# A change to a kernel

A Trainium2 kernel in Tile. Each change is traced through the code before it is run; then its result is given, and at the end why.

## The inputs

From the reference program:

~~~python
kernel_name = 'mk_xattn_seq_d1_seqx_r2_ee4a18'
_drawn_inputs = setup_inputs
def setup_inputs(seed: int=0):
    np.random.seed(seed)
    _w = jnp.asarray
    def _rec_inputs():
        import jax
        import jax.numpy as jnp
        _rk = jax.random.key(seed)
        x = 7.22e-05 + 1 * jax.random.normal(jax.random.fold_in(_rk, 1), (32, 512, 512), jnp.float32)
        _lenS = 512 - jax.random.randint(jax.random.fold_in(_rk, 7), (32,), 0, max(1, 512 // 4) + 1, jnp.int32)
        _lenS2 = 77 - jax.random.randint(jax.random.fold_in(_rk, 8), (32,), 0, max(1, 77 // 4) + 1, jnp.int32)
        _ctx_1024P = jax.random.normal(jax.random.fold_in(_rk, 11), (32, 16, 512), jnp.float32)
        _ctx_1024c = jax.random.dirichlet(jax.random.fold_in(_rk, 511), 0.3 * jnp.ones((16,), jnp.float32), (32, 77))
        _ctx_1024t = jnp.einsum('bsk,bkd->bsd', _ctx_1024c, _ctx_1024P)
        _ctx_1024t = _ctx_1024t * jax.lax.rsqrt(jnp.mean(jnp.square(_ctx_1024t)) + 1e-12) * 0.953939
        ctx_1024 = 4.13588e-05 + 0.999923 * (_ctx_1024t + 0.3 * jax.random.normal(jax.random.fold_in(_rk, 611), (32, 77, 512), jnp.float32))
        return (x, ctx_1024)
    x, ctx_1024 = _rec_inputs()
    def _L0_xattn_setup():
        import jax, jax.numpy as jnp
        import numpy as np
        EPS = 1e-06
        ROPE_BASE = 10000.0
        def rmsnorm(x, w):
            return x * jax.lax.rsqrt(jnp.mean(x * x, axis=-1, keepdims=True) + EPS) * w
        def rope(t, offset, head_dim):
            T = t.shape[1]
            half = head_dim // 2
            inv_freq = 1.0 / ROPE_BASE ** (jnp.arange(0, half, dtype=jnp.float32) / half)
            pos = jnp.arange(T, dtype=jnp.float32) + offset
            ang = pos[:, None] * inv_freq[None, :]
            cos = jnp.concatenate([jnp.cos(ang), jnp.cos(ang)], axis=-1)[None, :, None, :]
            sin = jnp.concatenate([jnp.sin(ang), jnp.sin(ang)], axis=-1)[None, :, None, :]
            t1, t2 = (t[..., :half], t[..., half:])
            rot = jnp.concatenate([-t2, t1], axis=-1)
            return t * cos + rot * sin
        key = jax.random.key(seed)
        ks = jax.random.split(key, 6)
        B, Td, Te, d = (4, 1024, 1024, 512)
        s = 1.0 / np.sqrt(d)
        return {'x': jax.random.normal(ks[0], (B, Td, d), jnp.float32), 'encoder_out': jax.random.normal(ks[1], (B, Te, d), jnp.float32), 'norm_w': jnp.ones((d,), jnp.float32), 'Wq': jax.random.normal(ks[2], (d, d), jnp.float32) * s, 'Wkv': jax.random.normal(ks[3], (2 * d, d), jnp.float32) * s, 'Wo': jax.random.normal(ks[4], (d, d), jnp.float32) * s, 'decoder_offset': 0}
    _L0_xattn_all = _L0_xattn_setup()
    _L0_xattn_in = {k: v for k, v in _L0_xattn_all.items() if k in ('norm_w', 'Wq', 'Wkv', 'Wo')}
    del _L0_xattn_all
    return {'x': x, 'ctx_1024': ctx_1024, 'L0_xattn_norm_w': _L0_xattn_in['norm_w'], 'L0_xattn_Wq': _L0_xattn_in['Wq'], 'L0_xattn_Wkv': _L0_xattn_in['Wkv'], 'L0_xattn_Wo': _L0_xattn_in['Wo']}
def setup_inputs(seed=0):
    import zlib
    import numpy as np
    out = dict(_drawn_inputs(seed))
    spreads = {'L0_xattn_norm_w': (1.0, 0.2)}
    factors = {}
    for name, (base, spread) in spreads.items():
        noise = np.random.default_rng([zlib.crc32(name.encode()), seed]).standard_normal(out[name].shape)
        drawn = base * np.exp(spread * noise) if base else spread * noise
        out[name] = jnp.asarray(drawn.astype(out[name].dtype))
    for name, factor in factors.items():
        out[name] = (out[name] * factor).astype(out[name].dtype)
    return out
~~~

## The kernel

This version passes the check below.

~~~python
from contextlib import ExitStack
import concourse.bass as bass
import concourse.tile as tile
from concourse import bass_isa, mybir
from concourse._compat import with_exitstack
from concourse.masks import make_identity
F16 = mybir.dt.float16
F32 = mybir.dt.float32
F32R = mybir.dt.float32r
AF = mybir.ActivationFunctionType
ALU = mybir.AluOpType
AX = mybir.AxisListType
PSUM = bass.MemoryType.PSUM
DRAM = bass.MemoryType.DRAM
B, T, D, NK, H, HD = 32, 512, 512, 77, 16, 32
P = 128
NC = D // P
NT = T // P
KP = 78
GB = 6
GROUPS = [(b0, min(GB, B - b0)) for b0 in range(0, B, GB)]
EPS = 1e-6
P_SCALE = 2.0 ** 15
V_SCALE = 2.0 ** 14
SWAP_HALVES = [(i + HD // 2) % HD for i in range(HD)]
@with_exitstack
def xattn_kernel(ctx: ExitStack, tc: tile.TileContext, xT, ctxT, nw, wqT, wkT, wvT, woT,
                 cosq, sinq, cosk, sink, outT):
    nc = tc.nc
    const = ctx.enter_context(tc.tile_pool(name="const", bufs=1))
    dram = ctx.enter_context(tc.tile_pool(name="dram", bufs=1, space=DRAM))
    xp = ctx.enter_context(tc.tile_pool(name="xp", bufs=1))
    ident = const.tile([P, P], F32, name="ident")
    make_identity(nc, ident)
    ones = const.tile([P, 1], F32, name="ones")
    nc.gpsimd.memset(ones, 1.0)
    mhalf = const.tile([P, NT], F32, name="mhalf")
    nc.gpsimd.memset(mhalf, -0.5)
    nw_sb = const.tile([P, NC], F32, name="nw_sb")
    nc.sync.dma_start(nw_sb, nw)
    cq = const.tile([P, T], F32, name="cq")
    sq_ = const.tile([P, T], F32, name="sq_")
    ck = const.tile([P, NK], F32, name="ck")
    sk = const.tile([P, NK], F32, name="sk")
    vinv = const.tile([P, len(GROUPS)], F32, name="vinv")
    wq_h = const.tile([P, NC, D], F32R, name="wq_h")
    wq_l = const.tile([P, NC, D], F32R, name="wq_l")
    wo_h = const.tile([P, NC, D], F32R, name="wo_h")
    wo_l = const.tile([P, NC, D], F32R, name="wo_l")
    kd = dram.tile([P, B, NC, 2 * KP], F32, name="kd")
    vd = dram.tile([B * NK, 2, D], F16, name="vd")
    def split(dst_h, dst_l, src):
        nc.scalar.copy(dst_h, src)
        nc.vector.tensor_tensor(dst_l, src, dst_h, ALU.subtract)
    with tc.tile_pool(name="kvw", bufs=1) as kvw, \
            tc.tile_pool(name="kvs", bufs=2) as kvs, \
            tc.tile_pool(name="kvp", bufs=4, space=PSUM) as kvp:
        wk_h = kvw.tile([P, NC, D], F32R, name="wk_h")
        wk_l = kvw.tile([P, NC, D], F32R, name="wk_l")
        wv_h = kvw.tile([P, NC, D], F32R, name="wv_h")
        wv_l = kvw.tile([P, NC, D], F32R, name="wv_l")
        def load_weight(w, dst_h, dst_l, scaled=False):
            raw = kvs.tile([P, NC, D], F32, name="raw", tag="raw")
            nc.sync.dma_start(raw, w.rearrange("(c p) d -> p c d", p=P))
            for c in range(NC):
                if scaled:
                    nc.vector.tensor_scalar(raw[:, c, :], raw[:, c, :], nw_sb[:, c : c + 1], None, ALU.mult)
                split(dst_h[:, c, :], dst_l[:, c, :], raw[:, c, :])
        def load_ctx(b0, n):
            nt = n * NK
            w = -(-nt // P) * P
            raw = kvs.tile([P, NC, 4 * P], F32, name="craw", tag="craw")
            c_h = kvs.tile([P, NC, 4 * P], F32R, name="c_h", tag="c_h")
            c_l = kvs.tile([P, NC, 4 * P], F32R, name="c_l", tag="c_l")
            nc.sync.dma_start(raw[:, :, :w], ctxT.rearrange("(c p) t -> p c t", p=P)[:, :, b0 * NK : b0 * NK + w])
            for c in range(NC):
                split(c_h[:, c, :w], c_l[:, c, :w], raw[:, c, :w])
            return c_h, c_l
        load_weight(wvT, wv_h, wv_l)
        first = load_ctx(*GROUPS[0])
        load_weight(wkT, wk_h, wk_l)
        nc.sync.dma_start(ck, cosk)
        nc.sync.dma_start(sk, sink)
        nc.sync.dma_start(cq, cosq)
        nc.sync.dma_start(sq_, sinq)
        for gi, (b0, n) in enumerate(GROUPS):
            nt = n * NK
            c_h, c_l = first if gi == 0 else load_ctx(b0, n)
            ntile = -(-nt // P)
            va = kvs.tile([P, 4, D], F32, name="va", tag="va")
            vmax = kvs.tile([P, 4], F32, name="vmax", tag="vmax")
            nc.gpsimd.memset(vmax, 0.0)
            for t in range(ntile):
                rows = min(P, nt - t * P)
                pv = kvp.tile([P, D], F32, name="pv", tag="acc")
                n_mm = 0
                for lh, rh in ((c_h, wv_h), (c_h, wv_l), (c_l, wv_h)):
                    for c in range(NC):
                        nc.tensor.matmul(pv, lh[:, c, t * P : (t + 1) * P], rh[:, c, :],
                                         start=n_mm == 0, stop=n_mm == 3 * NC - 1)
                        n_mm += 1
                nc.scalar.copy(va[:rows, t, :], pv[:rows])
                nc.vector.tensor_reduce(vmax[:rows, t : t + 1], pv[:rows], AX.X, ALU.max, apply_absolute_value=True)
            gm = kvs.tile([P, 1], F32, name="gm", tag="gm")
            nc.vector.tensor_reduce(gm, vmax, AX.X, ALU.max)
            ga = kvs.tile([P, 1], F32, name="ga", tag="ga")
            nc.gpsimd.partition_all_reduce(ga, gm, P, bass_isa.ReduceOp.max)
            nc.vector.tensor_scalar(ga, ga, 1e-30, None, ALU.max)
            vs = kvs.tile([P, 1], F32, name="vs", tag="vs")
            nc.vector.reciprocal(vs, ga)
            nc.vector.tensor_scalar(vs, vs, V_SCALE, None, ALU.mult)
            nc.vector.tensor_scalar(vinv[:, gi : gi + 1], ga, 1.0 / (V_SCALE * P_SCALE), None, ALU.mult)
            for t in range(ntile):
                rows = min(P, nt - t * P)
                v16 = kvs.tile([P, 2, D], F16, name="v16", tag="v16")
                nc.scalar.activation(v16[:rows, 0, :], va[:rows, t, :], AF.Copy, scale=vs[:rows])
                nc.vector.scalar_tensor_tensor(v16[:rows, 1, :], va[:rows, t, :], vs[:rows], v16[:rows, 0, :],
                                               ALU.mult, ALU.subtract)
                r0 = b0 * NK + t * P
                nc.sync.dma_start(vd[r0 : r0 + rows], v16[:rows])
            for g in range(NC):
                pk = kvp.tile([P, D], F32, name="pk", tag="acc")
                n_mm = 0
                for lh, rh in ((wk_h, c_h), (wk_h, c_l), (wk_l, c_h)):
                    for c in range(NC):
                        nc.tensor.matmul(pk[:, :nt], lh[:, c, g * P : (g + 1) * P], rh[:, c, :nt],
                                         start=n_mm == 0, stop=n_mm == 3 * NC - 1)
                        n_mm += 1
                kc = kvs.tile([P, GB, NK], F32, name="kc", tag="kc")
                ks = kvs.tile([P, GB, NK], F32, name="ks", tag="ks")
                kst = kvs.tile([P, GB, 2, KP], F32R, name="kst", tag="kst")
                pk3 = pk[:, :nt].rearrange("p (b k) -> p b k", k=NK)
                nc.vector.tensor_tensor(kc[:, :n], pk3, ck.unsqueeze(1).to_broadcast([P, n, NK]), ALU.mult)
                nc.vector.stream_shuffle(ks[:, :n], pk3, SWAP_HALVES)
                nc.gpsimd.tensor_tensor(ks[:, :n], ks[:, :n], sk.unsqueeze(1).to_broadcast([P, n, NK]), ALU.mult)
                nc.gpsimd.tensor_tensor(kc[:, :n], kc[:, :n], ks[:, :n], ALU.add)
                nc.gpsimd.memset(kst[:, :n, :, NK:KP].bitcast(F32), 0.0)
                nc.scalar.copy(kst[:, :n, 0, :NK], kc[:, :n])
                nc.vector.tensor_tensor(kst[:, :n, 1, :NK], kc[:, :n], kst[:, :n, 0, :NK], ALU.subtract)
                nc.sync.dma_start(kd[:, b0 : b0 + n, g, :],
                                  kst[:, :n].bitcast(F32).rearrange("p b x k -> p b (x k)"))
        load_weight(wqT, wq_h, wq_l, scaled=True)
        load_weight(woT, wo_h, wo_l)
    pers = ctx.enter_context(tc.tile_pool(name="pers", bufs=1))
    wk = ctx.enter_context(tc.tile_pool(name="wk", bufs=2))
    p_q = ctx.enter_context(tc.tile_pool(name="p_q", bufs=1, space=PSUM))
    p_s = ctx.enter_context(tc.tile_pool(name="p_s", bufs=2, space=PSUM))
    p_av = ctx.enter_context(tc.tile_pool(name="p_av", bufs=1, space=PSUM))
    p_o = ctx.enter_context(tc.tile_pool(name="p_o", bufs=1, space=PSUM))
    kbs, phs, pls = [], [], []
    for i in range(2):
        kb = pers.tile([P, NC, 4, 2 * KP], F32R, name=f"kb{i}")
        nc.gpsimd.memset(kb.bitcast(F32), 0.0)
        kbs.append(kb)
        for lst, nm in ((phs, "ph"), (pls, "pl")):
            t = pers.tile([P, NT, 4, P], F16, name=f"{nm}{i}")
            nc.gpsimd.memset(t, 0.0)
            lst.append(t)
    def batch_prep(b):
        x = xp.tile([P, NC, T], F32, name="x", tag="x", bufs=4)
        nc.sync.dma_start(x, xT[b].rearrange("(c p) t -> p c t", p=P))
        kb = kbs[b % 2]
        for j in range(4):
            nc.sync.dma_start(kb.bitcast(F32)[32 * j : 32 * j + 32, :, j, :], kd[32 * j : 32 * j + 32, b])
        v = wk.tile([NK, 2, D], F16, name="v", tag="v", bufs=2)
        nc.sync.dma_start(v, vd[b * NK : (b + 1) * NK])
        xh = wk.tile([P, NC, T], F32R, name="xh", tag="xh", bufs=1)
        nc.gpsimd.dma_start(xh, x)
        xl = wk.tile([P, NC, T], F32R, name="xl", tag="xl", bufs=1)
        for c in range(NC):
            nc.gpsimd.tensor_tensor(xl[:, c, :], x[:, c, :], xh[:, c, :], ALU.subtract)
        s = wk.tile([P, T], F32, name="s", tag="s", bufs=1)
        sqs = []
        for i in range(2):
            sq = wk.tile([P, 2, T], F32, name=f"sqr{i}", tag=f"sqr{i}", bufs=1)
            nc.scalar.activation(sq, x[:, 2 * i : 2 * i + 2, :], AF.Square)
            sqs.append(sq)
        nc.gpsimd.tensor_tensor(sqs[0], sqs[0], sqs[1], ALU.add)
        nc.gpsimd.tensor_tensor(s, sqs[0][:, 0, :], sqs[0][:, 1, :], ALU.add)
        ss = p_q.tile([P, T], F32, name="ss", tag="q")
        for t in range(NT):
            nc.tensor.matmul(ss[:, t : t + 1], s[:, t * P : (t + 1) * P], ones, start=True, stop=True)
        ms = wk.tile([P, NT], F32, name="ms", tag="ms")
        nc.vector.tensor_scalar(ms, ss[:, :NT], 1.0 / D, EPS, ALU.mult, ALU.add)
        rs = wk.tile([P, NT], F32, name="rs", tag="rs")
        nc.gpsimd.tensor_tensor(rs, ms, mhalf, ALU.pow)
        rb = p_q.tile([P, T], F32, name="rb", tag="q")
        for t in range(NT):
            nc.tensor.matmul(rb[:, t * P : (t + 1) * P], rs[:, t : t + 1].to_broadcast([P, P]), ident,
                             is_transpose=True, start=True, stop=True)
        cs = wk.tile([P, T], F32, name="cs", tag="cs")
        sn = wk.tile([P, T], F32, name="sn", tag="sn")
        nc.vector.tensor_tensor(cs, rb, cq, ALU.mult)
        nc.vector.tensor_tensor(sn, rb, sq_, ALU.mult)
        return x, xh, xl, cs, sn, kb, v
    def step_a(b, g, prep):
        x, xh, xl, cs, sn, kb, v = prep
        pq = p_q.tile([P, T], F32, name="pq", tag="q")
        n_mm = 0
        for lh, rh in ((wq_h, xh), (wq_l, xh), (wq_h, xl)):
            for c in range(NC):
                nc.tensor.matmul(pq, lh[:, c, g * P : (g + 1) * P], rh[:, c, :],
                                 start=n_mm == 0, stop=n_mm == 3 * NC - 1)
                n_mm += 1
        qc = wk.tile([P, T], F32, name="qc", tag="qc")
        qs = wk.tile([P, T], F32, name="qs", tag="qs")
        nc.vector.stream_shuffle(qs, pq, SWAP_HALVES)
        nc.vector.tensor_tensor(qc, pq, cs, ALU.mult)
        nc.gpsimd.tensor_tensor(qs, qs, sn, ALU.mult)
        nc.gpsimd.tensor_tensor(qc, qc, qs, ALU.add)
        qh = wk.tile([P, T], F32R, name="qh", tag="qh")
        ql = wk.tile([P, T], F32R, name="ql", tag="ql")
        nc.scalar.copy(qh, qc)
        nc.gpsimd.tensor_tensor(ql, qc, qh, ALU.subtract)
        i = (b * NC + g) % 2
        e = wk.tile([P, NT, 4, NK], F32, name="e", tag="e")
        nm = wk.tile([P, NT, 4], F32, name="nm", tag="nm")
        sm = wk.tile([P, NT, 4], F32, name="sm", tag="sm")
        for t in range(NT):
            ps = p_s.tile([P, 4, KP], F32, name="ps", tag="s")
            qt = slice(t * P, (t + 1) * P)
            nc.tensor.matmul(ps, qh[:, qt], kb[:, g, :, :KP], start=True, stop=False)
            nc.tensor.matmul(ps, qh[:, qt], kb[:, g, :, KP:], start=False, stop=False)
            nc.tensor.matmul(ps, ql[:, qt], kb[:, g, :, :KP], start=False, stop=True)
            nc.vector.tensor_reduce(nm[:, t, :], ps[:, :, :NK], AX.X, ALU.max, negate=True)
            for j in range(4):
                nc.scalar.activation(e[:, t, j, :], ps[:, j, :NK], AF.Exp, bias=nm[:, t, j : j + 1],
                                     accum_out=sm[:, t, j : j + 1])
        r = wk.tile([P, NT, 4], F32, name="r", tag="r")
        nc.vector.reciprocal(r, sm)
        e3 = e.rearrange("p t j k -> p (t j) k")
        nc.vector.scalar_tensor_tensor(e3, e3, P_SCALE,
                                       r.rearrange("p t j -> p (t j)").unsqueeze(2).to_broadcast([P, NT * 4, NK]),
                                       ALU.mult, ALU.mult)
        ph, pl = phs[i], pls[i]
        ph3 = ph.rearrange("p t j k -> p (t j) k")[:, :, :NK]
        pl3 = pl.rearrange("p t j k -> p (t j) k")[:, :, :NK]
        nc.scalar.copy(ph3, e3)
        nc.vector.tensor_tensor(pl3, e3, ph3, ALU.subtract)
        th = wk.tile([P, NT, 4, P], F16, name="th", tag="th")
        tl = wk.tile([P, NT, 4, P], F16, name="tl", tag="tl")
        for dst, src in ((th, ph), (tl, pl)):
            nc.sync.dma_start_transpose(dst.rearrange("k t j q -> k (t j) q"),
                                        src.rearrange("p t j k -> p (t j k)"))
        return th, tl
    def step_b(b, g, prep, pt, po):
        x, v = prep[0], prep[6]
        th, tl = pt
        av = p_av.tile([P, T], F32, name="av", tag="av")
        for k, (vi, t) in enumerate(((0, th), (1, th), (0, tl))):
            for j in range(4):
                h = 4 * g + j
                nc.tensor.matmul(av[32 * j : 32 * j + 32, :], v[:, vi, h * HD : (h + 1) * HD], t[:NK, :, j, :],
                                 start=k == 0, stop=k == 2)
        inv = vinv[:, b // GB : b // GB + 1]
        ah = wk.tile([P, T], F32R, name="ah", tag="ah")
        al = wk.tile([P, T], F32R, name="al", tag="al")
        nc.scalar.activation(ah, av, AF.Copy, scale=inv)
        nc.vector.scalar_tensor_tensor(al, av, inv, ah, ALU.mult, ALU.subtract)
        for m in range(NC):
            ms = slice(m * P, (m + 1) * P)
            nc.tensor.matmul(po[m], wo_h[:, g, ms], ah, start=g == 0, stop=False)
            nc.tensor.matmul(po[m], wo_l[:, g, ms], ah, start=False, stop=False)
            nc.tensor.matmul(po[m], wo_h[:, g, ms], al, start=False, stop=g == NC - 1)
        if g == NC - 1:
            o = outT[b].rearrange("(m p) t -> p m t", p=P)
            for m in range(NC):
                nc.vector.tensor_tensor(x[:, m, :], x[:, m, :], po[m], ALU.add)
                nc.sync.dma_start(o[:, m, :], x[:, m, :])
    po = None
    for b in range(B):
        prep = batch_prep(b)
        po = [p_o.tile([P, T], F32, name=f"po{m}", tag=f"po{m}") for m in range(NC)]
        for g in range(NC):
            pt = step_a(b, g, prep)
            step_b(b, g, prep, pt, po)
def _rope_tables(n, scale):
    import numpy as np
    half = HD // 2
    inv = (np.float32(1.0) / np.float32(10000.0) ** (np.arange(half, dtype=np.float32) / np.float32(half))).astype(np.float32)
    ang = np.arange(n, dtype=np.float32)[None, :] * inv[:, None]
    c, s = np.cos(ang).astype(np.float32), np.sin(ang).astype(np.float32)
    cos = np.tile(np.concatenate([c, c], 0), (P // HD, 1))
    sin = np.tile(np.concatenate([-s, s], 0), (P // HD, 1))
    return (cos * np.float32(scale)).astype(np.float32), (sin * np.float32(scale)).astype(np.float32)
def kernel(x, ctx_1024, L0_xattn_norm_w, L0_xattn_Wq, L0_xattn_Wkv, L0_xattn_Wo):
    import numpy as np
    import concourse.bacc as bacc
    from concourse.bass_utils import run_bass_kernel_spmd
    x, c, w = np.asarray(x), np.asarray(ctx_1024), np.asarray(L0_xattn_norm_w)
    wq, wkv, wo = np.asarray(L0_xattn_Wq), np.asarray(L0_xattn_Wkv), np.asarray(L0_xattn_Wo)
    ntok = GROUPS[-1][0] * NK + -(-GROUPS[-1][1] * NK // P) * P
    ctxT = np.zeros((D, ntok), np.float32)
    ctxT[:, : B * NK] = c.reshape(B * NK, D).T
    cosq, sinq = _rope_tables(T, 1.0)
    cosk, sink = _rope_tables(NK, 1.0 / np.sqrt(HD))
    arrays = {
        "xT": np.ascontiguousarray(x.transpose(0, 2, 1)),
        "ctxT": ctxT,
        "nw": np.ascontiguousarray(w.reshape(NC, P).T),
        "wqT": np.ascontiguousarray(wq.T),
        "wkT": np.ascontiguousarray(wkv[:D].T),
        "wvT": np.ascontiguousarray(wkv[D:].T),
        "woT": np.ascontiguousarray(wo.T),
        "cosq": cosq, "sinq": sinq, "cosk": cosk, "sink": sink,
    }
    nc = bacc.Bacc("TRN2", target_bir_lowering=False, num_devices=1)
    args = [nc.dram_tensor(f"in_{k}", a.shape, F32, kind="ExternalInput").ap() for k, a in arrays.items()]
    out = nc.dram_tensor("outT", (B, D, T), F32, kind="ExternalOutput").ap()
    with tile.TileContext(nc) as tc:
        xattn_kernel(tc, *args, out)
    r = run_bass_kernel_spmd(nc, [{f"in_{k}": a for k, a in arrays.items()}], core_ids=[0])
    return np.ascontiguousarray(r.results[0]["outT"].transpose(0, 2, 1))
~~~

## The check

Each version is built for the chip and then run in the instruction-level simulator with its race detector on. The run must end, and the outputs must be finite and agree with the reference within bounds. A version can fail by a data race, a semaphore race, a deadlock, NaN or inf, wrong values, a read of memory that it has not written, or a refusal by the build. The simulator fills memory that was never written with NaN and refuses most reads of bytes that still belong to an earlier tile. Tile gives a tile its slot at its first write; tiles of one tag take their slots in the order in which the code first writes them, while other ready work may be reordered; a deadlock over slots is found when the kernel is built.

## Change 1, to the kernel above

~~~diff
--- before.py
+++ after.py
@@ -143,10 +143,10 @@
         load_weight(woT, wo_h, wo_l)
     pers = ctx.enter_context(tc.tile_pool(name="pers", bufs=1))
     wk = ctx.enter_context(tc.tile_pool(name="wk", bufs=2))
-    p_q = ctx.enter_context(tc.tile_pool(name="p_q", bufs=1, space=PSUM))
-    p_s = ctx.enter_context(tc.tile_pool(name="p_s", bufs=2, space=PSUM))
+    p_q = ctx.enter_context(tc.tile_pool(name="p_q", bufs=2, space=PSUM))
+    p_s = ctx.enter_context(tc.tile_pool(name="p_s", bufs=3, space=PSUM))
     p_av = ctx.enter_context(tc.tile_pool(name="p_av", bufs=1, space=PSUM))
-    p_o = ctx.enter_context(tc.tile_pool(name="p_o", bufs=1, space=PSUM))
+    p_o = ctx.enter_context(tc.tile_pool(name="p_o", bufs=2, space=PSUM))
     kbs, phs, pls = [], [], []
     for i in range(2):
         kb = pers.tile([P, NC, 4, 2 * KP], F32R, name=f"kb{i}")
@@ -156,63 +156,66 @@
             t = pers.tile([P, NT, 4, P], F16, name=f"{nm}{i}")
             nc.gpsimd.memset(t, 0.0)
             lst.append(t)
-    def batch_prep(b):
-        x = xp.tile([P, NC, T], F32, name="x", tag="x", bufs=4)
-        nc.sync.dma_start(x, xT[b].rearrange("(c p) t -> p c t", p=P))
+    xs, xhs, xls, rss, vts, qhs, qls, pts, ahs, als = ({} for _ in range(10))
+    def load_x(b):
+        xs[b] = [xp.tile([P, 2, T], F32, name="x", tag="x", bufs=3) for _ in range(2)]
+        for i in range(2):
+            nc.sync.dma_start(xs[b][i], xT[b].rearrange("(c p) t -> p c t", p=P)[:, 2 * i : 2 * i + 2, :])
+    def load_kv(b):
         kb = kbs[b % 2]
         for j in range(4):
             nc.sync.dma_start(kb.bitcast(F32)[32 * j : 32 * j + 32, :, j, :], kd[32 * j : 32 * j + 32, b])
         v = wk.tile([NK, 2, D], F16, name="v", tag="v", bufs=2)
         nc.sync.dma_start(v, vd[b * NK : (b + 1) * NK])
-        xh = wk.tile([P, NC, T], F32R, name="xh", tag="xh", bufs=1)
-        nc.gpsimd.dma_start(xh, x)
-        xl = wk.tile([P, NC, T], F32R, name="xl", tag="xl", bufs=1)
-        for c in range(NC):
-            nc.gpsimd.tensor_tensor(xl[:, c, :], x[:, c, :], xh[:, c, :], ALU.subtract)
-        s = wk.tile([P, T], F32, name="s", tag="s", bufs=1)
+        vts[b] = v
+    def split_x(b, i):
+        xh = wk.tile([P, 2, T], F32R, name="xh", tag="xh", bufs=4)
+        xl = wk.tile([P, 2, T], F32R, name="xl", tag="xl", bufs=4)
+        nc.gpsimd.dma_start(xh, xs[b][i])
+        for c in range(2):
+            nc.gpsimd.tensor_tensor(xl[:, c, :], xs[b][i][:, c, :], xh[:, c, :], ALU.subtract)
+        xhs[b, i], xls[b, i] = xh, xl
+    def rms(b):
         sqs = []
         for i in range(2):
-            sq = wk.tile([P, 2, T], F32, name=f"sqr{i}", tag=f"sqr{i}", bufs=1)
-            nc.scalar.activation(sq, x[:, 2 * i : 2 * i + 2, :], AF.Square)
+            sq = wk.tile([P, 2, T], F32, name="sqr", tag="sqr", bufs=2)
+            nc.scalar.activation(sq, xs[b][i], AF.Square)
+            nc.gpsimd.tensor_tensor(sq[:, 0, :], sq[:, 0, :], sq[:, 1, :], ALU.add)
             sqs.append(sq)
-        nc.gpsimd.tensor_tensor(sqs[0], sqs[0], sqs[1], ALU.add)
-        nc.gpsimd.tensor_tensor(s, sqs[0][:, 0, :], sqs[0][:, 1, :], ALU.add)
-        ss = p_q.tile([P, T], F32, name="ss", tag="q")
+        s = sqs[0][:, 0, :]
+        nc.gpsimd.tensor_tensor(s, s, sqs[1][:, 0, :], ALU.add)
+        ss = p_o.tile([P, T], F32, name="ss", tag="po")
         for t in range(NT):
             nc.tensor.matmul(ss[:, t : t + 1], s[:, t * P : (t + 1) * P], ones, start=True, stop=True)
         ms = wk.tile([P, NT], F32, name="ms", tag="ms")
         nc.vector.tensor_scalar(ms, ss[:, :NT], 1.0 / D, EPS, ALU.mult, ALU.add)
-        rs = wk.tile([P, NT], F32, name="rs", tag="rs")
+        rs = wk.tile([P, NT], F32, name="rs", tag="rs", bufs=3)
         nc.gpsimd.tensor_tensor(rs, ms, mhalf, ALU.pow)
-        rb = p_q.tile([P, T], F32, name="rb", tag="q")
-        for t in range(NT):
-            nc.tensor.matmul(rb[:, t * P : (t + 1) * P], rs[:, t : t + 1].to_broadcast([P, P]), ident,
-                             is_transpose=True, start=True, stop=True)
-        cs = wk.tile([P, T], F32, name="cs", tag="cs")
-        sn = wk.tile([P, T], F32, name="sn", tag="sn")
-        nc.vector.tensor_tensor(cs, rb, cq, ALU.mult)
-        nc.vector.tensor_tensor(sn, rb, sq_, ALU.mult)
-        return x, xh, xl, cs, sn, kb, v
-    def step_a(b, g, prep):
-        x, xh, xl, cs, sn, kb, v = prep
+        rss[b] = rs
+    def q_proj(n):
+        b, g = divmod(n, NC)
         pq = p_q.tile([P, T], F32, name="pq", tag="q")
         n_mm = 0
-        for lh, rh in ((wq_h, xh), (wq_l, xh), (wq_h, xl)):
-            for c in range(NC):
-                nc.tensor.matmul(pq, lh[:, c, g * P : (g + 1) * P], rh[:, c, :],
-                                 start=n_mm == 0, stop=n_mm == 3 * NC - 1)
-                n_mm += 1
+        for i in range(2):
+            for lh, rh in ((wq_h, xhs[b, i]), (wq_l, xhs[b, i]), (wq_h, xls[b, i])):
+                for c in range(2):
+                    nc.tensor.matmul(pq, lh[:, 2 * i + c, g * P : (g + 1) * P], rh[:, c, :],
+                                     start=n_mm == 0, stop=n_mm == 3 * NC - 1)
+                    n_mm += 1
         qc = wk.tile([P, T], F32, name="qc", tag="qc")
         qs = wk.tile([P, T], F32, name="qs", tag="qs")
         nc.vector.stream_shuffle(qs, pq, SWAP_HALVES)
-        nc.vector.tensor_tensor(qc, pq, cs, ALU.mult)
-        nc.gpsimd.tensor_tensor(qs, qs, sn, ALU.mult)
+        nc.vector.tensor_tensor(qc, pq, cq, ALU.mult)
+        nc.gpsimd.tensor_tensor(qs, qs, sq_, ALU.mult)
         nc.gpsimd.tensor_tensor(qc, qc, qs, ALU.add)
         qh = wk.tile([P, T], F32R, name="qh", tag="qh")
         ql = wk.tile([P, T], F32R, name="ql", tag="ql")
         nc.scalar.copy(qh, qc)
         nc.gpsimd.tensor_tensor(ql, qc, qh, ALU.subtract)
-        i = (b * NC + g) % 2
+        qhs[n], qls[n] = qh, ql
+    def scores(n):
+        b, g = divmod(n, NC)
+        qh, ql, kb, rs = qhs.pop(n), qls.pop(n), kbs[b % 2], rss[b]
         e = wk.tile([P, NT, 4, NK], F32, name="e", tag="e")
         nm = wk.tile([P, NT, 4], F32, name="nm", tag="nm")
         sm = wk.tile([P, NT, 4], F32, name="sm", tag="sm")
@@ -223,29 +226,31 @@
             nc.tensor.matmul(ps, qh[:, qt], kb[:, g, :, KP:], start=False, stop=False)
             nc.tensor.matmul(ps, ql[:, qt], kb[:, g, :, :KP], start=False, stop=True)
             nc.vector.tensor_reduce(nm[:, t, :], ps[:, :, :NK], AX.X, ALU.max, negate=True)
+            nc.vector.tensor_scalar(nm[:, t, :], nm[:, t, :], rs[:, t : t + 1], None, ALU.mult)
             for j in range(4):
                 nc.scalar.activation(e[:, t, j, :], ps[:, j, :NK], AF.Exp, bias=nm[:, t, j : j + 1],
-                                     accum_out=sm[:, t, j : j + 1])
+                                     scale=rs[:, t : t + 1], accum_out=sm[:, t, j : j + 1])
         r = wk.tile([P, NT, 4], F32, name="r", tag="r")
         nc.vector.reciprocal(r, sm)
         e3 = e.rearrange("p t j k -> p (t j) k")
         nc.vector.scalar_tensor_tensor(e3, e3, P_SCALE,
                                        r.rearrange("p t j -> p (t j)").unsqueeze(2).to_broadcast([P, NT * 4, NK]),
                                        ALU.mult, ALU.mult)
-        ph, pl = phs[i], pls[i]
+        ph, pl = phs[n % 2], pls[n % 2]
         ph3 = ph.rearrange("p t j k -> p (t j) k")[:, :, :NK]
         pl3 = pl.rearrange("p t j k -> p (t j) k")[:, :, :NK]
-        nc.scalar.copy(ph3, e3)
+        nc.gpsimd.tensor_scalar(ph3, e3, 1.0, 0.0, ALU.mult, ALU.add)
         nc.vector.tensor_tensor(pl3, e3, ph3, ALU.subtract)
         th = wk.tile([P, NT, 4, P], F16, name="th", tag="th")
         tl = wk.tile([P, NT, 4, P], F16, name="tl", tag="tl")
         for dst, src in ((th, ph), (tl, pl)):
             nc.sync.dma_start_transpose(dst.rearrange("k t j q -> k (t j) q"),
                                         src.rearrange("p t j k -> p (t j k)"))
-        return th, tl
-    def step_b(b, g, prep, pt, po):
-        x, v = prep[0], prep[6]
-        th, tl = pt
+        pts[n] = th, tl
+    def values(n):
+        b, g = divmod(n, NC)
+        th, tl = pts.pop(n)
+        v = vts[b]
         av = p_av.tile([P, T], F32, name="av", tag="av")
         for k, (vi, t) in enumerate(((0, th), (1, th), (0, tl))):
             for j in range(4):
@@ -253,27 +258,51 @@
                 nc.tensor.matmul(av[32 * j : 32 * j + 32, :], v[:, vi, h * HD : (h + 1) * HD], t[:NK, :, j, :],
                                  start=k == 0, stop=k == 2)
         inv = vinv[:, b // GB : b // GB + 1]
-        ah = wk.tile([P, T], F32R, name="ah", tag="ah")
-        al = wk.tile([P, T], F32R, name="al", tag="al")
+        ah = wk.tile([P, T], F32R, name="ah", tag="ah", bufs=6)
+        al = wk.tile([P, T], F32R, name="al", tag="al", bufs=6)
         nc.scalar.activation(ah, av, AF.Copy, scale=inv)
         nc.vector.scalar_tensor_tensor(al, av, inv, ah, ALU.mult, ALU.subtract)
-        for m in range(NC):
-            ms = slice(m * P, (m + 1) * P)
-            nc.tensor.matmul(po[m], wo_h[:, g, ms], ah, start=g == 0, stop=False)
-            nc.tensor.matmul(po[m], wo_l[:, g, ms], ah, start=False, stop=False)
-            nc.tensor.matmul(po[m], wo_h[:, g, ms], al, start=False, stop=g == NC - 1)
-        if g == NC - 1:
-            o = outT[b].rearrange("(m p) t -> p m t", p=P)
-            for m in range(NC):
-                nc.vector.tensor_tensor(x[:, m, :], x[:, m, :], po[m], ALU.add)
-                nc.sync.dma_start(o[:, m, :], x[:, m, :])
-    po = None
-    for b in range(B):
-        prep = batch_prep(b)
-        po = [p_o.tile([P, T], F32, name=f"po{m}", tag=f"po{m}") for m in range(NC)]
+        ahs[n], als[n] = ah, al
+    def out_proj(b, m):
+        po = p_o.tile([P, T], F32, name="po", tag="po")
+        ms = slice(m * P, (m + 1) * P)
         for g in range(NC):
-            pt = step_a(b, g, prep)
-            step_b(b, g, prep, pt, po)
+            ah, al = ahs[NC * b + g], als[NC * b + g]
+            nc.tensor.matmul(po, wo_h[:, g, ms], ah, start=g == 0, stop=False)
+            nc.tensor.matmul(po, wo_l[:, g, ms], ah, start=False, stop=False)
+            nc.tensor.matmul(po, wo_h[:, g, ms], al, start=False, stop=g == NC - 1)
+        x = xp.tile([P, T], F32, name="xr", tag="xr", bufs=3)
+        nc.sync.dma_start(x, xT[b, ms, :])
+        nc.vector.tensor_tensor(x, x, po, ALU.add)
+        nc.sync.dma_start(outT[b, ms, :], x)
+    N = B * NC
+    LQ, LA, LO = 2, 2, 1
+    load_x(0)
+    load_kv(0)
+    split_x(0, 0)
+    split_x(0, 1)
+    rms(0)
+    for n in range(-LQ, N + LA + LO + NC):
+        b, g = divmod(n, NC)
+        if 0 <= n < N:
+            scores(n)
+        if 0 <= n - LA < N:
+            values(n - LA)
+        if 0 <= n + LQ < N:
+            q_proj(n + LQ)
+        if 0 <= n - LA - LO - NC + 1 < N:
+            out_proj(*divmod(n - LA - LO - NC + 1, NC))
+        b, g = divmod(n + LQ + NC, NC)
+        if 0 < b < B:
+            if g == 0:
+                load_x(b)
+                rms(b)
+            elif g == 1:
+                load_kv(b)
+            elif g == 2:
+                split_x(b, 0)
+            else:
+                split_x(b, 1)
 def _rope_tables(n, scale):
     import numpy as np
     half = HD // 2
~~~

### Trace

1. Hunks in order.
- Pools: `p_q` 1→2, `p_s` 2→3, `p_o` 1→2 buffers.
- `batch_prep` splits into `load_x` (two [P,2,T] tiles per batch, tag "x", bufs 3), `load_kv`, `split_x` ("xh"/"xl", [P,2,T], bufs 4) and `rms` ("sqr" bufs 2, `ss` moved to `p_o` tag "po", `rs` bufs 3). `rb`, `cs`, `sn`, `s` are removed.
- `q_proj`: matmuls reordered by half; rope uses `cq`, `sq_` unscaled.
- `scores`: `nm` multiplied by `rs`, Exp gets `scale=rs`; `ph3` written by GpSimd `tensor_scalar`.
- `values`: `ah`/`al` bufs 6.
- `out_proj`: one "po" tile per (b,m), new "xr" tile (bufs 3) in `xp`.
- The driver becomes a software pipeline with LQ=2, LA=2, LO=1.

2. PSUM banks. "q" 2, "s" 3 (4×78×4 = 1248 B, one bank each), "av" 1, "po" 2 (`ss` and `po` share the tag). Total 8 of 8. `kvp` is closed before these open.

3. SBUF, KV phase, per partition. const: four weights 32 KiB, `cq`/`sq_` 4 KiB, ident and small tiles about 1.5 KiB, so about 37.5. `xp`: "x" 3×4 = 12, "xr" 3×2 = 6, so 18 against 32 before. The phase shrinks.

4. SBUF, main phase. `pers`: kb 2×(4×4×156×4 = 9984 B) = 19.5 KiB, ph/pl 4×4 = 16, so 35.5. `wk`: v 2×2 = 4, xh 16, xl 16, sqr 8, qc/qs/qh/ql 16, e 2×4928 B = 9.6, th/tl 16, ah/al 24, small tiles under 1, so about 110.6. Total 37.5+18+35.5+110.6 ≈ 202 KiB against about 208 usable. The margin is about 6 KiB, outside the 5 KiB band, so it fits.

5. Schedule with numbers. Prologue serves batch 0. The prep index is n+6: `load_x(b)`/`rms(b)` at n=4b−6, `load_kv(b)` at 4b−5, `split_x(b,0)` at 4b−4, `split_x(b,1)` at 4b−3. For n=−2: divmod(4,4) = (1,0). `q_proj(4b)` runs at n=4b−2, after both splits. `scores` of b run at n=4b..4b+3, `values` of b at 4b+2..4b+5, `out_proj(b,m)` at n=4b+6+m. Last trip: range ends at 134, n=133 gives `out_proj` index 127. All 128 (b,m) are stored.

6. Slots of "x" (3). Batch 0 takes two. At n=−2, x(1,0) takes the third; x(1,1) needs x(0,0), whose readers (`split_x(0,0)`, `rms(0)`) are earlier. Generally x(b,1) needs x(b−1,0), last read at 4b−8, and x(b,0) needs x(b−2,1). No cycle.

7. "xh"/"xl" (4): `split_x(b,0)` at 4b−4 needs batch b−2's tile, last read by `q_proj(4b−5)` at n=4b−7. Free. "rs" (3): rs(b) at 4b−6 needs rs(b−3), last read at 4b−9. "qh": written at n for n+2, after `scores(n)` read qh(n) in the same trip; two slots suffice.

8. "th"/"tl" (2). `scores(n)` comes before `values(n − LA)` in a trip. th(n) needs the slot of th(n−2), read by `values(n−2)`, later in program order. Is it a cycle? `values(n−2)` needs th(n−2), v, the "av" slot, and "ah" slots. None depends on the transpose th(n). Tile may reorder other ready work, so the transposing DMA is held until the slot frees. Its dependants checked next.

9. "ah"/"al" (6). ah(k) is written at n=k+2 and needs ah(k−6) released. ah(4b+g) is read until `out_proj(b,3)` at n=4b+9. Batch 0: ah0..ah5 take six slots (n=2..7). ah6 is written at n=8 and needs ah0, released only after `out_proj(0,3)` at n=9. ah7 (n=9) needs ah1, also after `out_proj(0,3)`. Does `out_proj(0,3)` depend on ah6? It needs ah0..3, a "po" slot and "xr". "po" order of first writes: ss(0), ss(1) at −2, ss(2) at 2, po(0,0) at 6, ss(3) at 6, po(0,1), po(0,2), po(0,3) at 9, po(1,0) at 10. ss(3) needs x(3,*), whose slots need x(1,1), x(2,0) readers: `split_x(2,0)` at n=4 needs xh of batch 0, freed at n=1. None touches ah6. po(1,0) needs ah7, which follows po(0,3): consistent. The scheduler can pull `out_proj(0,3)` ahead; no slot cycle.

10. "v" (2). v(b) is written at n=4b−5 and needs v(b−2), read until `values` at n=4b−3, later in program order. Those `values` calls depend on ah slots, hence po(b−3,·) and ss(b), not on v(b). This closes like step 9.

11. The persistent `kbs[b % 2]`, which has no slot rotation. `load_kv(b)` at n=4b−5 overwrites `kbs[b % 2]`, last holding batch b−2. Batch b−2's `scores` run at n=4b−8..4b−5. In trip 4b−5, `scores(4b−5)` is traced before `load_kv(b)`, so the write follows the last read. Check b=2: `load_kv(2)` at n=3, after `scores(3)`, g=3 of batch 0. b=1: n=−1 writes kb1, unused before. Batch b−1 uses the other buffer. Correct by exactly one position. `phs[n % 2]` is rewritten in `scores(n+2)` after the transpose read traced in `scores(n)`; a tracked write-after-read.

12. Arithmetic. Rope is linear, and the rms factor is per token. In `ps` partitions are query tokens of tile t; `rs[:, t]` comes from `ss[:, t]` whose partitions are tokens t×128+p. The Trainium skill, "ScalarE: Activation LUTs", gives func(scale×in+bias) with per-partition pointers: exp(rs×s − rs×max), and rs>0 keeps the max. `s` sums chunk 0+1 then 2+3. In `q_proj`, weight chunk 2i+c meets x chunk c of half i; 12 matmuls, `stop` at 11. `inv` index uses b//6 unchanged. The residual `xT[b, ms, :]` matches `po` rows m.

13. New operands. `nc.gpsimd.tensor_scalar(ph3, e3, 1.0, 0.0, ...)` reads and writes SBUF only, fp32 in, fp16 out. `pl3 = e3 − ph3` reads the stored high part, so the rounding mode of GpSimd is absorbed. The add `x + po` has one PSUM input. `ss` writes columns 0..3 and only `ss[:, :NT]` is read. Each `po` starts with `start=g == 0`, clearing bits left by `ss` in that bank. Padding columns of ph/pl keep the memset zeros.

14. Weighing. No certain fault was found. The possible one is a slot deadlock at th, v or ah, where release lies later in program order; steps 8 to 10 show no dependency cycle. Next is SBUF space at about 202 KiB. The riskiest access is the `kb` overwrite in `load_kv`, closed by `scores(n)` standing first in the trip, before the `elif g == 1` branch. The forecast is a pass.

Verdict before the run: it passes the check (chance of passing: 66 in 100).

### Result

The version passed the check.

## Why change 1 passed

A near version deadlocked:

~~~text
DeadlockException: Deadlock detected!
Tile x_1678 (needed by I-1680, InstDMACopy from kernel.py::163) is waiting for a slot of tag 'x' (without tag= or offset=, a tile's tag is its name) of pool 'xp' (bufs=5); all of that tag's slots are held by x_1317, x_1318, x_1376, x_1377, x_1677.
Tile pq_2298 (needed by I-2299, InstMatmult from kernel.py::202) is waiting for a slot of tag 'q' of pool 'p_q' (bufs=2); all of that tag's slots are held by pq_2058, pq_2185.
Tile v_2227 (needed by I-2228, InstDMACopy from kernel.py::169) is waiting for a slot of tag 'v' (without tag= or offset=, a tile's tag is its name) of pool 'wk' (bufs=2); all of that tag's slots are held by v_1423, v_1793.
[cut]
~~~

From that version to this one:

~~~diff
--- before.py
+++ after.py
@@ -159,5 +159,5 @@
     xs, xhs, xls, rss, vts, qhs, qls, pts, ahs, als = ({} for _ in range(10))
     def load_x(b):
-        xs[b] = [xp.tile([P, 2, T], F32, name="x", tag="x", bufs=5) for _ in range(2)]
+        xs[b] = [xp.tile([P, 2, T], F32, name="x", tag="x", bufs=3) for _ in range(2)]
         for i in range(2):
             nc.sync.dma_start(xs[b][i], xT[b].rearrange("(c p) t -> p c t", p=P)[:, 2 * i : 2 * i + 2, :])
@@ -272,5 +272,6 @@
             nc.tensor.matmul(po, wo_l[:, g, ms], ah, start=False, stop=False)
             nc.tensor.matmul(po, wo_h[:, g, ms], al, start=False, stop=g == NC - 1)
-        x = xs[b][m // 2][:, m % 2, :]
+        x = xp.tile([P, T], F32, name="xr", tag="xr", bufs=3)
+        nc.sync.dma_start(x, xT[b, ms, :])
         nc.vector.tensor_tensor(x, x, po, ALU.add)
         nc.sync.dma_start(outT[b, ms, :], x)
~~~

The weak place is the slot life of tag "x". The deciding rule is the check's: tiles of one tag are first written in code order.

In the near version, `x = xs[b][m // 2][:, m % 2, :]` kept x(0,0) live until `out_proj(0,1)` at n=7. With `bufs=5`, the sixth tile, x(2,1) at n=2, found no slot. The message shows five holders and x_1678 waiting; the names come in three pairs, one pair per `load_x`, so x_1678 is x(2,1).

The cycle closes through tag "po". `rms(2)` needs x(2,1) to write ss(2) at n=2. The tile po(0,0) at n=6 is first written only after ss(2). Freeing x(0,0) needs po(0,0) and po(0,1). The `pq` and `v` waits are likely downstream: batch 2's `q_proj` cannot finish without `split_x(2,1)`, and v(1) is held until `values(7)`, whose "ah" slot is freed only after `out_proj(0,3)`. Tile finds such a deadlock while building, so no program results.

The passing version reloads the residual with `x = xp.tile([P, T], F32, name="xr", tag="xr", bufs=3)` and `nc.sync.dma_start(x, xT[b, ms, :])`. The "x" tiles are then read only by `rms` and `split_x`. With `bufs=3`, x(b,1) at n=4b−6 waits for x(b−1,0), last read at 4b−8, and x(b,0) waits for x(b−2,1), last read at 4b−11. Both reads are earlier in code order. A chip run: not run.

The trace in hindsight. Step 6 decided it with "last read at 4b−8", and step 9 followed ss(3) back through the "x" slots in "po" order. Neither step named the "xr" reload as the line that makes this hold. Step 14 ranked the `kb` overwrite as riskiest and left "x" off its deadlock list.

Step 13 took the GpSimd fp32-to-fp16 `tensor_scalar` as legal without a page for it; the build accepted it. The result settles, for the build and the simulator, the late releases at "th", "v" and "ah" (steps 8 to 10) and the SBUF fit of about 202 KiB.

To carry over. When a loop is software-pipelined and an early stage shares a pool tag with a late stage, list each tag's first writes in code order and check that no slot is freed only by a tile that stands, in a shared tag's order, behind a tile that needs that slot. Recount an input tile's last reader whenever the residual add reads it.
